# A change to a kernel

A Trainium2 kernel in raw Bass. Each change is traced through the code before it is run; then its result is given, and at the end why.

## The inputs

The reference program's inputs, by name, type and shape:

~~~text
x: float32 [3125, 64]
src: int32 [103125]
dst: int32 [103125]
edge_attr_16: float32 [103125, 16]
edge_attr_64: float32 [103125, 64]
edge_attr_9: float32 [103125, 9]
L0_gnn_W_in: float32 [64, 128]
L0_gnn_b_in: float32 [128]
L0_gnn_eW1: float32 [4, 256, 64]
L0_gnn_eb1: float32 [4, 64]
L0_gnn_eW2: float32 [4, 64, 64]
L0_gnn_eb2: float32 [4, 64]
L0_gnn_nW1: float32 [4, 192, 128]
L0_gnn_nb1: float32 [4, 128]
L0_gnn_nW2: float32 [4, 128, 128]
L0_gnn_nb2: float32 [4, 128]
L0_gnn_W_out: float32 [128, 64]
L0_gnn_b_out: float32 [64]
L1_gnn_Wq: float32 [64, 128]
L1_gnn_Cqk: float32 [64, 9, 128]
L1_gnn_Cv: float32 [64, 9, 128]
L1_gnn_k_w1: float32 [64, 64]
L1_gnn_k_b1: float32 [64]
L1_gnn_k_w2: float32 [64, 128]
L1_gnn_k_b2: float32 [128]
L1_gnn_v_w1: float32 [64, 64]
L1_gnn_v_b1: float32 [64]
L1_gnn_v_w2: float32 [64, 128]
L1_gnn_v_b2: float32 [128]
L1_gnn_W_out: float32 [128, 64]
L1_gnn_W_self: float32 [64, 64]
L1_gnn_gamma: float32 [64]
L1_gnn_beta: float32 [64]
L2_gnn_W1: float32 [144, 64]
L2_gnn_b1: float32 [64]
L2_gnn_W2: float32 [64, 64]
L2_gnn_b2: float32 [64]
L2_gnn_W3: float32 [128, 64]
L2_gnn_b3: float32 [64]
~~~

## The kernel

This version passes the check below. Parts that the changes do not touch are left out, as marked.

~~~python
from contextlib import ExitStack
import concourse.bass as bass
from concourse import mybir
ALU = mybir.AluOpType
ACT = mybir.ActivationFunctionType
AX = mybir.AxisListType
F32 = mybir.dt.float32
BF16 = mybir.dt.bfloat16
I32 = mybir.dt.int32
P = 128
N = 3125
NE = 103125
NB = -(-N // P)
NPAD = NB * P
W = 8
# ... lines 16 to 23 left out
GT = 4
GE = GT * P
PER = {"s": 1, "d": 1}
TILES = {o: groups(PER[o]) * PER[o] for o in "sd"}
G = TILES["d"] // GT
D = 64
# ... lines 30 to 32 left out
CH = 5
CHN = CH * P
HALF = CHN // 2
# ... lines 36 to 38 left out
A, S = 16, 9
H, HD = 8, 16
# ... lines 41 to 51 left out
KQ = 16
# ... lines 53 to 56 left out
PT = (NE + NB * NB * (P - 1)) // P
PT = -(-PT // W) * W
# ... lines 59 to 64 left out
class Signal:
    def __init__(self, nc, ctx, name):
        self.sem = ctx.enter_context(nc.semaphore("s_" + name))
        self.n = 0
    def at(self, ins, by=1):
        self.n += by
        ins.then_inc(self.sem, by)
# ... lines 72 to 74 left out
    def live(self, s):
        return not self.fixed or 0 <= self.t - s < self.n
    def has(self, s, lag):
        return not self.fixed or self.t - s - lag >= 0
    def i(self, s):
        return self.t - s if self.fixed else self.t * self.u + (self.j - s)
    def buf(self, s, n=2):
        return (self.j - s) % n
    def uses(self, s, n=2):
        return (self.t - s) // n + 1 if self.fixed else self.t * (self.u // n) + (self.j - s) // n + 1
def turns(eng, n, depth, lead, body, unroll=2):
    total = n + depth
    lead = -(-lead // unroll) * unroll
    loops = (n - 1 - lead) // unroll
    if loops < 2:
        lead, loops = total, 0
    for t in range(lead):
        body(Turn(n, unroll, t, t % unroll, True))
    if loops:
        with eng.Fori(lead // unroll, lead // unroll + loops) as r:
            for j in range(unroll):
                body(Turn(n, unroll, r, j, False))
        for t in range(lead + loops * unroll, total):
            body(Turn(n, unroll, t, t % unroll, True))
def build(nc, x_in, src_in, dst_in, ea16, ea64, ea9, L0_W_in, L0_b_in, L0_eW1, L0_eb1, L0_eW2, L0_eb2, L0_nW1,
# ... lines 100 to 102 left out
    with ExitStack() as ctx:
        signals = {}
        def sig(name):
            if name not in signals:
                signals[name] = Signal(nc, ctx, name)
            return signals[name]
        def sb(name, shape, dt=F32):
            return ctx.enter_context(nc.sbuf_tensor(name, shape, dt))
        def dram(name, shape, dt=F32):
            return nc.dram_tensor(name, shape, dt, kind="Internal").ap()
        PS = ctx.enter_context(nc.psum_tensor("psum", [P, 8 * 512], F32))
        bank = [PS[:, b * 512:(b + 1) * 512] for b in range(8)]
# ... lines 115 to 121 left out
        def step(ins):
            done.at(ins)
            dve.wait_ge(done.sem, done.n)
# ... lines 125 to 134 left out
        before = sb("before", [P, P])
# ... lines 136 to 163 left out
        def split_bias(row3, parts3, work):
            hi, mid, low, left = work
# ... lines 166 to 183 left out
        sq = sb("sq", [P, NB, D])
# ... lines 185 to 206 left out
        def tmp(name, shape, dt=F32):
            return pre.enter_context(nc.sbuf_tensor(name, shape, dt))
# ... lines 209 to 254 left out
        def ts(name, shape, dt=F32):
            return sorting.enter_context(nc.sbuf_tensor(name, shape, dt))
# ... lines 257 to 265 left out
        iota_ps, earlier = bank[2][:, 0:P], bank[2][:, P:2 * P]
# ... lines 267 to 424 left out
        def digits_of(k, s_):
# ... lines 426 to 428 left out
            dve.tensor_tensor(oh_lo[j][:], iota_ps.unsqueeze(1).broadcast_to([P, W, P]),
                              lo8[:, bass.ds(i * W, W)].unsqueeze(2).broadcast_to([P, W, P]), ALU.is_equal).then_inc(digits.sem, 1)
# ... lines 431 to 467 left out
            def turn(k):
                if k.live(0):
                    if k.has(0, 2):
                        dve.wait_ge(counted.sem, counted.n + k.i(0) - 1)
                    digits_of(k, 0)
# ... lines 473 to 477 left out
            def turn(k):
                if k.live(0):
                    i, j = k.i(0), k.buf(0)
                    pe.wait_ge(digits.sem, digits.n + i + 1)
                    pe.nop(nofuse=True)
                    for t in range(W):
                        ins = pe.matmul(bank[3][:, 0:NB], oh_lo[j][:, t, :], oh_hi[j][:, t, :], start=False, stop=True, skip_group_check=True)
                    ins.then_inc(counted.sem, 1)
# ... lines 486 to 494 left out
        def places_sp():
            def turn(k):
                if k.live(0):
                    i, j = k.i(0), k.buf(0)
                    if k.has(0, 2):
                        sp.wait_ge(turned_lo.sem, turned_lo.n + i - 1)
                        sp.nop(nofuse=True)
                    sp.dma_start(lo_bc[j][:], lorow[bass.ds(i * (W * P), W * P)].partition_broadcast(P)).then_inc(lo_in[j].sem, 16)
                    if k.has(0, 2):
                        sp.wait_ge(tie_set.sem, tie_set.n + i - 1)
                        sp.nop(nofuse=True)
                    sp.dma_start(node_bc[j][:], noderow[bass.ds(i * (W * P), W * P)].partition_broadcast(P)).then_inc(node_in[j].sem, 16)
# ... lines 507 to 509 left out
            def turn(k):
                if k.live(2):
                    i, j = k.i(2), k.buf(2)
                    pe.wait_ge(snapped.sem, snapped.n + i + 1)
                    pe.wait_ge(turned_lo.sem, turned_lo.n + i + 1)
                    if k.has(2, 1):
                        pe.wait_ge(picked.sem, picked.n + i * 3 - 2)
                    pe.nop(nofuse=True)
                    for t in range(W):
                        ins = pe.matmul(bank[5][:, t * NB:(t + 1) * NB], oh_loT[:, t * P:(t + 1) * P], snap[j][:, t * NB:(t + 1) * NB], start=True, stop=True)
                    ins.then_inc(gathered.sem, 1)
                if k.live(1):
                    i, j = k.i(1), k.buf(1)
                    pe.wait_ge(digits.sem, digits.n + i + 1)
                    if k.has(1, 1):
                        pe.wait_ge(snapped.sem, snapped.n + i)
                    pe.nop(nofuse=True)
                    pe.matmul(bank[4][:, 0:(W + 1) * NB], ident[:], snap[1 - j][:, W * NB:(W + 1) * NB].unsqueeze(1).broadcast_to([P, W + 1, NB]),
                              start=True, stop=True, skip_group_check=True)
                    for t in range(W):
                        ins = pe.matmul(bank[4][:, (t + 1) * NB:(W + 1) * NB], oh_lo[j][:, t, :],
                                        oh_hi[j][:, t, :].unsqueeze(1).broadcast_to([P, W - t, NB]), start=False, stop=True, skip_group_check=True)
                    ins.then_inc(prefixed.sem, 1)
            turns(pe, NT8, 2, 5, turn)
        def places_act():
            def turn(k):
                if k.live(1):
                    i, j = k.i(1), k.buf(1)
                    act.wait_ge(prefixed.sem, prefixed.n + i + 1)
                    if k.has(1, 2):
                        act.wait_ge(gathered.sem, gathered.n + i - 1)
                    act.copy(snap[j][:], bank[4][:, 0:(W + 1) * NB]).then_inc(snapped.sem, 1)
            turns(act, NT8, 2, 5, turn)
        def places_dve():
            def turn(k):
                if k.live(2):
# ... lines 546 to 554 left out
                    dve.tensor_tensor(pos8[:, bass.ds(i * W, W)], nrank[:], ties[j][:], ALU.add).then_inc(picked.sem, 1)
# ... lines 556 to 559 left out
                if k.live(1):
# ... lines 561 to 564 left out
                    dve.tensor_scalar(oh_loT[:], lo_bc[j][:], lane[:, 0:1], None, ALU.is_equal).then_inc(turned_lo.sem, 1)
                    if k.has(1, 1):
                        dve.wait_ge(tie_set.sem, tie_set.n + i)
                    dve.tensor_copy(nodec[:], node8[:, bass.ds(i * W, W)]).then_inc(column_set.sem, 1)
# ... lines 569 to 617 left out
        def transpose_nodes(src_t, dst_t):
# ... lines 619 to 627 left out
            def nodes_act():
                for i in range(NCH):
                    act.wait_ge(turned.sem, turned.n + i + 1)
                    act.copy(dst_t[:, i * CHN:(i + 1) * CHN], PS[0:D, i % 2 * 1024:i % 2 * 1024 + CHN]).then_inc(evicted.sem, 1)
# ... lines 632 to 683 left out
        def node_products(of, wide):
# ... lines 685 to 689 left out
            def products_dve():
                for i in range(NCH):
                    dve.wait_ge(product.sem, product.n + i + 1)
                    dve.tensor_tensor(
                        ptab[:, i * CH * D:(i + 1) * CH * D].rearrange("p (b f) -> p b f", f=D), out_of(i)[:, :, 0, :],
                        b1[:].unsqueeze(1).broadcast_to([P, CH, D]), ALU.add).then_inc(p_kept.sem, 1)
# ... lines 696 to 706 left out
            def products_act():
                for i in range(NCH):
# ... lines 709 to 711 left out
                    act.copy(rows_of[i % 2], out_of(i)[:, :, 1, :]).then_inc(evicted.sem, 1)
# ... lines 713 to 929 left out
        def pairs_pe(t):
# ... lines 931 to 969 left out
            if 0 <= u < NG16:
# ... lines 971 to 976 left out
                to = bank[4 + u % 2][:, 0:2 * W * NB]
# ... lines 978 to 988 left out
        whole, left = TILES["s"] // P, TILES["s"] % P
# ... lines 990 to 1058 left out
        def factor_act():
# ... lines 1060 to 1062 left out
            def turn(k):
# ... lines 1064 to 1076 left out
                if k.live(5):
# ... lines 1078 to 1082 left out
                    act.copy(eo[j][:, :, 0:OKV], PS[:, lo * 512:lo * 512 + EW * OKV].rearrange("p (t f) -> p t f", f=OKV)).then_inc(e_out.sem, 1)
# ... lines 1084 to 1089 left out
                if k.live(3):
# ... lines 1091 to 1094 left out
                    act.copy(einT[j][:], bank[0][0:D, 0:EW * P]).then_inc(e_turnT.sem, 1)
# ... lines 1096 to 1131 left out
        def net_buffers(of):
            stack = ctx.enter_context(ExitStack())
            def nb(name, shape, dt=F32):
                return stack.enter_context(nc.sbuf_tensor(f"{name}_{of}", shape, dt))
# ... lines 1136 to 1143 left out
        def edge_messages(o, local, feature=None, opening={}):
# ... lines 1145 to 1153 left out
            def messages_sp():
                def turn(k):
                    if k.live(0):
                        i, j = k.i(0), k.buf(0)
                        if k.has(0, 2):
                            sp.wait_ge(oht_set.sem, oht_set.n + i - 1)
                            sp.nop(nofuse=True)
                        sp.dma_start(kr[j][:], keyrow[o][bass.ds(i * (W * P), W * P)].partition_broadcast(P)).then_inc(keys_in[j].sem, 16)
                        if k.fixed and k.t == 2 and "sp" in opening:
                            opening["sp"]()
                        if feature:
                            if k.has(0, 2):
                                sp.wait_ge(fe_turned.sem, fe_turned.n + i - 1)
                                sp.nop(nofuse=True)
                            sp.dma_start(fe[j][:], slot_rows[:, bass.ds(i * (W * FD), W * FD)]).then_inc(feat_in[j].sem, 16)
                turns(sp, n, depth, lead, turn, AHEAD)
            def messages_pool():
                def turn(k):
                    if k.live(0):
                        i, j = k.i(0), k.buf(0, AHEAD)
                        pool.wait_ge(gi_set.sem, gi_set.n + i + 1)
                        if k.has(0, AHEAD):
                            pool.wait_ge(pre_done.sem, pre_done.n + i - (AHEAD - 1))
                        pool.nop(nofuse=True)
                        for c_ in range(W):
                            pool.indirect_dma_start(gx[j][:, c_, :], None, xr, bass.IndirectOffsetOnAxis(ap=gi[j][:, c_:c_ + 1], axis=0)).then_inc(rows_in[j].sem, 16)
                turns(pool, n, depth, lead, turn, AHEAD)
            def messages_pe():
                def turn(k):
# ... lines 1183 to 1209 left out
                    if k.live(4):
# ... lines 1211 to 1216 left out
                        for q in range(GT):
                            ins = pe.matmul(bank[2][:, q * P:(q + 1) * P], h1[:, q * P:(q + 1) * P], w2[:], start=False, stop=True,
                                            skip_group_check=True)
# ... lines 1220 to 1232 left out
            def messages_act():
                def turn(k):
                    if k.fixed and k.t == 5 and "act" in opening:
                        opening["act"]()
                    if k.live(4):
                        i, j = k.i(4), k.buf(4)
                        act.wait_ge(pre_turned.sem, pre_turned.n + i + 1)
                        if k.has(4, 1):
                            act.wait_ge(second.sem, second.n + i)
                        act.activation(h1[:], bank[1][:, :], ACT.Silu).then_inc(silu1.sem, 1)
                    if feature and k.live(3):
                        i, j = k.i(3), k.buf(3)
                        act.wait_ge(fe_turned.sem, fe_turned.n + i + 1)
                        if k.has(3, 1):
                            act.wait_ge(local_done.sem, local_done.n + i)
                        act.copy(feT[:], bank[4][0:4 * FD, 0:2 * P]).then_inc(fe_kept.sem, 1)
                    if k.live(4):
                        i, j = k.i(4), k.buf(4)
                        act.wait_ge(second.sem, second.n + i + 1)
                        if k.has(4, 2):
                            act.wait_ge(summed.sem, summed.n + i - 1)
                        act.activation(msg[j][:], bank[2][:, :], ACT.Silu).then_inc(silu2.sem, 1)
                turns(act, n, depth, lead, turn, AHEAD)
            def messages_dve():
                def turn(k):
                    if k.fixed and k.t == 7 and "dve" in opening:
                        opening["dve"]()
                    if k.live(0):
# ... lines 1261 to 1263 left out
                        dve.tensor_copy(gi[j][:], gidx[o][:, bass.ds(i * W, W)]).then_inc(gi_set.sem, 1)
                    if k.live(3):
# ... lines 1266 to 1269 left out
                        dve.tensor_scalar(oht[:], kr[j][:], lane[:, 0:1], None, ALU.is_equal).then_inc(oht_set.sem, 1)
                    if k.live(5):
# ... lines 1272 to 1274 left out
                        dve.tensor_tensor(
                            ohs[j][:], node_iota[:].unsqueeze(1).broadcast_to([P, W, P]),
                            key[o][:, bass.ds(i * W, W)].unsqueeze(2).broadcast_to([P, W, P]), ALU.is_equal).then_inc(oh_set.sem, 1)
# ... lines 1278 to 1330 left out
        def gather_p(i):
            bl = blocks_of(pe, "s", i)
            for t in range(W):
                ins = pe.matmul(bank[0][:, t * D:(t + 1) * D], oht[:, t * P:(t + 1) * P],
                                ptab[:, bass.ds(bl[t // PER["s"]] * D, D)], start=True, stop=True)
# ... lines 1336 to 1361 left out
        def node_stage(l, last):
# ... lines 1363 to 1365 left out
            next_ps = PS[:, 6 * 512:6 * 512 + CHN].rearrange("p (b k f) -> p b k f", b=CH, k=2)
            def stage_pe():
# ... lines 1368 to 1371 left out
                def first_of_two(i):
                    if i >= 2:
                        pe.wait_ge(z_silu.sem, z_silu.n + i - 1)
                    for k in range(2):
                        s_ = slice(i * CHN + k * HALF, i * CHN + (k + 1) * HALF)
                        to = bank[2 * (i % 2) + k][:, 0:HALF]
                        pe.matmul(to, m1a[:], hT[:, s_], start=True, stop=False)
                        ins = pe.matmul(to, m1b[:], aggT[:, s_], start=False, stop=True)
# ... lines 1380 to 1388 left out
                def products(i):
# ... lines 1390 to 1396 left out
                    for b in range(CH):
# ... lines 1398 to 1400 left out
                        else:
                            ins = pe.matmul(PS[:, 6 * 512 + b * P:6 * 512 + (b + 1) * P], h_, w1[:].rearrange("p k f -> p (k f)"), start=True, stop=True)
# ... lines 1403 to 1412 left out
            def stage_act():
                act.wait_ge(m_in.sem, m_in.n)
                def silu(i):
# ... lines 1416 to 1418 left out
                    of = PS[:, 2 * (i % 2) * 512:(2 * (i % 2) + 2) * 512].rearrange("p (k n) -> p k n", k=2)[:, :, 0:HALF]
                    act.activation(z1s[i % 2][:].rearrange("p (k n) -> p k n", k=2), of, ACT.Silu, bias=c1[:, 0:1]).then_inc(z_silu.sem, 1)
                def evict(i):
# ... lines 1422 to 1424 left out
                    act.copy(qsts[i % 2][:], next_ps[:, :, 1, :]).then_inc(evicted.sem, 1)
# ... lines 1426 to 1434 left out
            def stage_dve():
# ... lines 1436 to 1439 left out
                def h(i):
                    dve.wait_ge(z2_done.sem, z2_done.n + i + 1)
                    s_ = hT[:, i * CHN:(i + 1) * CHN].rearrange("p (k n) -> p k n", k=2)
                    dve.scalar_tensor_tensor(s_, halves(4), c2[:, 0:1], s_, ALU.add, ALU.add).then_inc(h_set.sem, 1)
                def keep(i):
                    dve.wait_ge(formed.sem, formed.n + i + 1)
                    dve.tensor_tensor(ptab[:, i * CH * D:(i + 1) * CH * D].rearrange("p (b f) -> p b f", f=D), next_ps[:, :, 0, :],
                                      b1[:].unsqueeze(1).broadcast_to([P, CH, D]), ALU.add).then_inc(p_kept.sem, 1)
                def add(i):
                    dve.wait_ge(formed.sem, formed.n + i + 1)
                    s_ = xn[:, i * CH:(i + 1) * CH, :]
                    dve.tensor_tensor(s_, s_, out_ps, ALU.add).then_inc(summed_up.sem, 1)
                    dve.wait_ge(summed_up.sem, summed_up.n + i + 1)
                    step(dve.tensor_tensor(s_, s_, b_out[:].unsqueeze(1).broadcast_to([P, CH, D]), ALU.add))
# ... lines 1454 to 1508 left out
        def chunk_banks(l):
            m = 0
            for h in range(2):
                ng = chunk_part(l, h)[1] // GT
# ... lines 1513 to 1515 left out
        def chunk_pe(l):
            pe.wait_ge(chunk_in.sem, chunk_in.n)
            kept = chunk_kept.n
            for m, h, g0, ng in chunk_banks(l):
# ... lines 1520 to 1522 left out
                for g in range(ng):
                    ins = pe.transpose(bank[4 + m % 4][0:GT * FD, g * P:(g + 1) * P],
                                       chunk[h][:, (g0 + g) * GT:(g0 + g + 1) * GT, :].rearrange("p t r -> p (t r)"), ident[:])
                chunk_turned.at(ins)
        def chunk_act(l):
            turned = chunk_turned.n - len(list(chunk_banks(l)))
            act.wait_ge(features_out.sem, features_out.n)
            for m, h, g0, ng in chunk_banks(l):
                act.wait_ge(chunk_turned.sem, turned + m + 1)
                chunk_kept.at(act.copy(turnedc[h][:, g0 * P:(g0 + ng) * P], bank[4 + m % 4][0:GT * FD, 0:ng * P]))
        def features_out_sp(l):
            sp.wait_ge(chunk_kept.sem, chunk_kept.n)
            sp.nop(nofuse=True)
            for h in range(2):
                t0, w = chunk_part(l, h)
                to = shT[:, t0 * P:(t0 + w) * P].rearrange("s (g t e) -> s t g e", t=GT, e=P)
                rows_out.at(sp.dma_start(slot_rows[:, t0 * FD:(t0 + w) * FD], chunk[h][:, 0:w, :].rearrange("p t r -> p (t r)")), 16)
                to_n = nodeT[1 + t0 * P:1 + (t0 + w) * P].rearrange("(a g t e) -> a t g e", a=1, t=GT, e=P)
                for t in range(GT):
                    features_out.at(sp.dma_start(to_n[:, t, :, :], turnedc[h][t * FD + F_NODE:t * FD + F_NODE + 1, 0:w // GT * P].rearrange("s (g e) -> s g e", e=P)), 16)
                    features_out.at(sp.dma_start(to[:, t, :, :], turnedc[h][t * FD + F_SH:t * FD + F_SH + S, 0:w // GT * P].rearrange("s (g e) -> s g e", e=P)), 16)
# ... lines 1544 to 1555 left out
        def t1(name, shape, dt=F32):
            return ctx1.enter_context(nc.sbuf_tensor(name, shape, dt))
# ... lines 1558 to 1604 left out
        def pair_scatter_pool(c):
# ... lines 1606 to 1609 left out
            pair_gone[j].at(pool.indirect_dma_start(
                pair_slots, bass.IndirectOffsetOnAxis(ap=pair_row[:, c:c + 1], axis=0), key["s"][:, c:c + 1], None,
                bounds_check=PT * P - 1, oob_is_err=False), 16)
# ... lines 1613 to 1625 left out
        sp.nop(nofuse=True)
# ... lines 1627 to 1634 left out
        def q_pe():
            for m in range(NY):
# ... lines 1637 to 1644 left out
                if m % 2 and i < NCH:
# ... lines 1646 to 1648 left out
                    for b in range(CH):
                        at = i % 2 * 1024 + b * P
                        ins = pe.matmul(PS[:, at:at + P], xT[:, i * CHN + b * P:i * CHN + (b + 1) * P], wq[:], start=True, stop=True)
                    ins.then_inc(product.sem, 1)
        def q_act():
            for i in range(NCH):
                act.wait_ge(product.sem, product.n + i + 1)
                at = i % 2 * 1024
                act.copy(qtab[:, i * CHN:(i + 1) * CHN], PS[:, at:at + CHN]).then_inc(evicted.sem, 1)
# ... lines 1658 to 1686 left out
        def t2(name, shape, dt=F32):
            return loop1.enter_context(nc.sbuf_tensor(name, shape, dt))
        gi1 = [t2(f"gi1{j}", [P, GT], I32) for j in range(2)]
        gx2 = [t2(f"gx2{j}", [P, GT, XW]) for j in range(AHEAD)]
        sh_last = [t2(f"sh_last{j}", [P, GT]) for j in range(2)]
        wkv = [t2(f"wkv{j}", [P, GT, WD]) for j in range(2)]
        shb = [t2(f"shb{j}", [P, KC, GE]) for j in range(2)]
        xT2 = [oh[:, j * GT:(j + 1) * GT, :].rearrange("p t e -> p (t e)") for j in range(2)]
        xa = [t2(f"xa{j}", [P, KC, GE]) for j in range(2)]
        oht1 = [oht[:, j * GE:(j + 1) * GE] for j in range(2)]
        kv = [t2(f"kv{j}", [P, GT, OKV]) for j in range(2)]
        qk = t2("qk", [P, GT, H * HD])
        att = [t2(f"att{j}", [P, GT * H]) for j in range(2)]
        join()
        names1 = (["gi1_set", "turned1", "xT_set", "xa_set", "sh_set", "gx_read", "q_here", "oht1_set", "qk_set", "att_set", "att_kept"]
                  + [f"{x}{p}" for x in ("main", "sum", "kv") for p in range(GT // 2)])
# ... lines 1703 to 1712 left out
        def logits_sp():
            def turn(k):
                if k.live(0):
                    i, j = k.i(0), k.buf(0)
                    upto(sp, "oht1_set", k, 0, 2)
                    sp.nop(nofuse=True)
                    sp.dma_start(kr[j][:, 0:GE], keyrow["d"][bass.ds(i * GE, GE)].partition_broadcast(P)).then_inc(keys_in1[j].sem, 16)
                    upto(sp, "xa_set", k, 0, 2)
                    sp.nop(nofuse=True)
                    for s_ in range(S - 1):
                        sp.dma_start(shb[j][s_ % 2 * D:(s_ % 2 + 1) * D, s_ // 2, :],
                                     shT[s_:s_ + 1, bass.ds(i * GE, GE)].rearrange("a n -> (a n)").partition_broadcast(D)).then_inc(feat_in1[j].sem, 16)
            turns(sp, G, depth1, lead1, turn, AHEAD)
        def logits_pool():
            def turn(k):
                if k.live(0):
                    i, j, r = k.i(0), k.buf(0), k.buf(0, AHEAD)
                    upto(pool, "gi1_set", k, 0)
                    upto(pool, "turned1", k, 0, AHEAD)
                    upto(pool, "gx_read", k, 0, AHEAD)
                    pool.nop(nofuse=True)
                    for t in range(GT):
                        pool.indirect_dma_start(gx2[r][:, t, :], None, xr2, bass.IndirectOffsetOnAxis(ap=gi1[j][:, t:t + 1], axis=0)).then_inc(rows_in1[r].sem, 16)
                    for c in range(SIDE * i, SIDE * (i + 1)):
                        pair_scatter_pool(c)
            pool.wait_ge(pair_set.sem, pair_set.n)
            turns(pool, G, depth1, G + depth1, turn, AHEAD)
            for c in range(SIDE * G, TW):
                pair_scatter_pool(c)
        def logits_pe():
# ... lines 1743 to 1753 left out
            def turn(k):
                main_x(k, 0)
                main_x(k, 1)
                if k.live(3):
                    i, j = k.i(3), k.buf(3)
                    upto(pe, "oht1_set", k, 3)
                    upto(pe, "qk_set", k, 3, 1)
                    pe.nop(nofuse=True)
                    bl = blocks_of(pe, "d", i, GT)
                    for t in range(GT):
                        ins = pe.matmul(bank[4][:, t * P:(t + 1) * P], oht1[j][:, t * P:(t + 1) * P], qtab[:, bass.ds(bl[t] * P, P)], start=True, stop=True)
                    ins.then_inc(s1["q_here"].sem, 1)
                if k.live(1):
                    i, j, r = k.i(1), k.buf(1), k.buf(1, AHEAD)
                    pe.wait_ge(rows_in1[r].sem, rows_in1[r].n + k.uses(1, AHEAD) * (16 * GT))
                    upto(pe, "xT_set", k, 1, 1)
                    pe.nop(nofuse=True)
                    for t in range(GT):
                        ins = pe.transpose(bank[0][0:D, t * P:(t + 1) * P], gx2[r][:, t, 0:D], ident[:])
                    ins.then_inc(s1["turned1"].sem, 1)
                main_x(k, 2)
                main_x(k, 3)
            turns(pe, G, depth1, lead1, turn, AHEAD)
        def logits_act():
            def turn(k):
                if k.live(4):
# ... lines 1780 to 1783 left out
                    act.dma_start(vtab[:, bass.ds(i * (GT * H * HD), GT * H * HD)].rearrange("p (t f) -> p t f", f=H * HD),
                                  kv[j][:, :, H * HD:OKV]).then_inc(v_out[j].sem, 16)
                if k.live(2):
# ... lines 1787 to 1790 left out
                    act.dma_start(wkv[j][:], wide_rows[:, bass.ds(i * GT, GT), :]).then_inc(wrows_in[j].sem, 16)
                if k.live(4):
# ... lines 1793 to 1795 left out
                    act.copy(attall[:, bass.ds(i * (GT * H), GT * H)], att[j][:]).then_inc(s1["att_kept"].sem, 1)
                if k.live(1):
# ... lines 1798 to 1800 left out
                    act.copy(xT2[j][0:D, :], bank[0][0:D, :])
                    act.copy(xT2[j][D:P, :], bank[0][0:D, :]).then_inc(s1["xT_set"].sem, 1)
            turns(act, G, depth1, lead1, turn, AHEAD)
        def logits_dve():
# ... lines 1805 to 1830 left out
            def turn(k):
                if k.live(0):
                    i, j = k.i(0), k.buf(0)
                    if k.has(0, 2):
                        r = k.buf(2, AHEAD)
                        dve.wait_ge(rows_in1[r].sem, rows_in1[r].n + k.uses(2, AHEAD) * (16 * GT))
                    dve.tensor_copy(gi1[j][:], gidx["d"][:, bass.ds(i * GT, GT)]).then_inc(s1["gi1_set"].sem, 1)
                factors(k, 1, 4)
                if k.live(4):
# ... lines 1840 to 1844 left out
                    dve.tensor_tensor(qk[:], kv[j][:, :, 0:H * HD], bank[4][:, :].rearrange("p (t f) -> p t f", t=GT), ALU.mult).then_inc(s1["qk_set"].sem, 1)
# ... lines 1846 to 1848 left out
                if k.live(3):
# ... lines 1850 to 1852 left out
                    dve.tensor_scalar(oht1[j], kr[j][:, 0:GE], lane[:, 0:1], None, ALU.is_equal).then_inc(s1["oht1_set"].sem, 1)
                if k.live(3):
                    i, j = k.i(3), k.buf(3)
                    dve.tensor_copy(sh_last[j][:], last_sh[:, bass.ds(i * GT, GT)]).then_inc(s1["sh_set"].sem, 1)
# ... lines 1857 to 1862 left out
            turns(dve, G, depth1, lead1, turn, AHEAD)
# ... lines 1864 to 1871 left out
        for j in range(AHEAD):
            rows_in1[j].n += 16 * GT * (G // AHEAD)
# ... lines 1874 to 1883 left out
        def t4(name, shape, dt=F32):
            return loop3.enter_context(nc.sbuf_tensor(name, shape, dt))
# ... lines 1886 to 1913 left out
        def rows1_act():
            for q in range(MQ // 4):
                act.wait_ge(rows_turned1.sem, rows_turned1.n + q + 1)
                act.copy(lrow[:, q * 4 * P:(q + 1) * 4 * P], bank[q % 4][:, :]).then_inc(rows_kept1.sem, 1)
# ... lines 1918 to 1930 left out
        def across(order):
            pe.wait_ge(done.sem, done.n)
            pe.nop(nofuse=True)
            for x in range(3):
                ins = pe.matmul(PS[0:1, 4 * 512 + x * P:4 * 512 + (x + 1) * P], ends[:, x:x + 1], ident[:], start=True, stop=True)
# ... lines 1936 to 1938 left out
            step(dve.tensor_copy(oht[0:1, 0:3 * P], PS[0:1, 4 * 512:4 * 512 + 3 * P]))
            for k in range(1, KQ):
                to, of = (k, k - 1) if order > 0 else (KQ - 1 - k, KQ - k)
                linked = to if order > 0 else of
                step(dve.tensor_tensor(ctmp[:], crow[:, :, of], erow[:, 2, :, of], ALU.add))
                step(dve.tensor_tensor(ctmp[:], ctmp[:], erow[:, 0, :, of], ALU.max))
                step(dve.tensor_tensor(crow[:, :, to], ctmp[:], erow[:, 1, :, linked], ALU.add))
# ... lines 1946 to 1960 left out
        def back1_dve():
            for q in range(MQ // 4):
                dve.wait_ge(back_turned.sem, back_turned.n + q + 1)
                for m in range(4):
                    a = by_tile[:, q * 4 + m, :, :]
                    ins = dve.tensor_tensor(a, a, bank[q % 4][:, m * P:(m + 1) * P].rearrange("p (h k) -> p h k", k=KQ), ALU.subtract)
                ins.then_inc(less_set.sem, 1)
        def exp_act():
            act.wait_ge(less_set.sem, less_set.n + MQ // 4)
            for c in range(4):
                part_ = attall[:, c * TILES["d"] * H // 4:(c + 1) * TILES["d"] * H // 4]
                act.activation(part_, part_, ACT.Exp).then_inc(ex_set.sem, 1)
# ... lines 1973 to 2001 left out
        def t3(name, shape, dt=F32):
            return loop2.enter_context(nc.sbuf_tensor(name, shape, dt))
# ... lines 2004 to 2015 left out
        def psum_of(j, t):
            b = 1 + 3 * j + t // 3
            return PS[:, b * 512 + t % 3 * AW:b * 512 + (t % 3 + 1) * AW]
        def sums_sp():
            def turn(k):
                if k.live(0):
                    i, r = k.i(0), k.buf(0, AHEAD)
                    upto(sp, "msg_set", k, 0, AHEAD)
                    sp.nop(nofuse=True)
                    sp.dma_start(v_in[r][:].rearrange("p t f -> p (t f)"), vtab[:, bass.ds(i * (W * H * HD), W * H * HD)]).then_inc(v_here[r].sem, 16)
            turns(sp, G2, depth2, lead2, turn, AHEAD)
        def sums_pe():
            def turn(k):
                if k.live(2):
                    i, j = k.i(2), k.buf(2)
                    upto(pe, "oh1_set", k, 2)
                    upto(pe, "msg_set", k, 2)
                    upto(pe, "exs", k, 2)
                    if k.has(2, 2):
                        pe.wait_ge(acc_set.sem, acc_set.n + (i - 1) * W)
                    pe.nop(nofuse=True)
                    for t in range(W):
                        ins = pe.matmul(psum_of(j, t), ohs2[j][:, t, :], msg1[j][:, t, :], start=True, stop=True)
                    ins.then_inc(s1["summed1"].sem, 1)
            turns(pe, G2, depth2, lead2, turn, AHEAD)
        def sums_act():
            def turn(k):
                if k.live(1):
                    i, j = k.i(1), k.buf(1)
                    upto(act, "summed1", k, 1, 2)
                    act.nop(nofuse=True)
                    act.copy(msg1[j][:, :, 0:H * (HD + 1)].rearrange("p t (h d) -> p t h d", h=H)[:, :, :, HD],
                             attall[:, bass.ds(i * (W * H), W * H)].rearrange("p (t h) -> p t h", h=H)).then_inc(s1["exs"].sem, 1)
            turns(act, G2, depth2, lead2, turn, AHEAD)
        def sums_dve():
            def turn(k):
                if k.live(1):
                    i, j, r = k.i(1), k.buf(1), k.buf(1, AHEAD)
                    upto(dve, "summed1", k, 1, 2)
                    dve.tensor_tensor(
                        ohs2[j][:], node_iota[:].unsqueeze(1).broadcast_to([P, W, P]),
                        key["d"][:, bass.ds(i * W, W)].unsqueeze(2).broadcast_to([P, W, P]), ALU.is_equal).then_inc(s1["oh1_set"].sem, 1)
                    dve.wait_ge(v_here[r].sem, v_here[r].n + k.uses(1, AHEAD) * 16)
                    dve.tensor_tensor(
                        msg1[j][:, :, 0:H * (HD + 1)].rearrange("p t (h d) -> p t h d", h=H)[:, :, :, 0:HD],
                        v_in[r][:].rearrange("p t (h d) -> p t h d", h=H),
                        attall[:, bass.ds(i * (W * H), W * H)].rearrange("p (t h) -> p t h", h=H).unsqueeze(3).broadcast_to([P, W, H, HD]),
                        ALU.mult).then_inc(s1["msg_set"].sem, 1)
                if k.live(3):
                    i, j = k.i(3), k.buf(3)
                    upto(dve, "summed1", k, 3)
                    dve.nop(nofuse=True)
                    for t, b in enumerate(blocks_of(dve, "d", i)):
                        a = (acc, acc_odd)[t % 2][:, bass.ds(b * AW, AW)]
                        if t >= 2 or k.has(3, 1):
                            dve.wait_ge(acc_set.sem, acc_set.n + i * W + t - 1)
                            dve.nop(nofuse=True)
                        dve.tensor_tensor(a, a, psum_of(j, t), ALU.add).then_inc(acc_set.sem, 1)
            turns(dve, G2, depth2, lead2, turn, AHEAD)
# ... lines 2075 to 2090 left out
        def update1_dve():
            step(dve.tensor_tensor(acc[:], acc[:], acc_odd[:], ALU.add))
            dve.tensor_copy(deg[:], av[:, :, AW - 1])
            for i in range(NCH):
# ... lines 2095 to 2099 left out
                for b in range(CH):
                    ins = dve.tensor_tensor(
                        upd[:, b * P:(b + 1) * P].rearrange("p (h d) -> p h d", h=H), a4[:, b, :, 0:HD],
                        den[:, b * H:(b + 1) * H].unsqueeze(2).broadcast_to([P, H, HD]), ALU.mult)
# ... lines 2104 to 2109 left out
        def update1_pe():
            for i in range(NCH):
# ... lines 2112 to 2115 left out
                for b in range(CH):
                    ins = pe.transpose(PS[:, b * P:(b + 1) * P], upd[:, b * P:(b + 1) * P], ident[:])
# ... lines 2118 to 2126 left out
        def update1_act():
            for i in range(NCH):
# ... lines 2129 to 2131 left out
                act.copy(updT[:], PS[:, 0:CHN]).then_inc(evicted.sem, 1)
# ... lines 2133 to 2148 left out
        step(dve.tensor_tensor(att_o[:], att_o[:], mu[:].unsqueeze(1).broadcast_to(across), ALU.subtract))
        step(dve.tensor_scalar(att_o[:, NB - 1, :], att_o[:, NB - 1, :], real[:, 0:1], None, ALU.mult))
        step(dve.tensor_tensor(sq[:], att_o[:], att_o[:], ALU.mult))
        step(dve.tensor_reduce(part[:], sq[:].rearrange(by_f), AX.X, ALU.add))
# ... lines 2153 to 2161 left out
        step(dve.tensor_tensor(att_o[:], att_o[:], part[:].unsqueeze(1).broadcast_to(across), ALU.mult))
        step(dve.tensor_tensor(att_o[:], att_o[:], beta[:].unsqueeze(1).broadcast_to(across), ALU.add))
        step(dve.tensor_tensor(xn[:], xn[:], att_o[:], ALU.add))
        layernorm(xn)
        ctx1.close()
        net, gi, gx, msg, h1, pre_s, aggT, ohs = net_buffers("l2")
        fe = [sb(f"fe{j}", [P, W * FD]) for j in range(2)]
        feT = sb("feT", [4 * FD, 2 * P])
        qst_c = sb("qst_c", [P, CH, D])
        dinv = sb("dinv", [P, NB])
        some = sb("some", [P, NB])
        pair_val = sb("pair_val", [P, PT])
        pair_int = sb("pair_int", [P, PT], I32)
        pair_from, pair_to = sb("pair_from", [P, PT]), sb("pair_to", [P, PT])
# ... lines 2176 to 2182 stand in the diff
        zero_b = sb("zero_b", [1, 512], BF16)
        step(dve.memset(aggT[:], 0.0))
        transpose_nodes(xn, xT)
        node_products(xT, w1n)
        def degrees():
            dve.memset(zero_b[:], 0.0)
            dve.tensor_scalar(some[:], deg[:], 0.0, None, ALU.is_gt)
            var_done.at(dve.tensor_scalar(dinv[:], deg[:], 1.0, None, ALU.max))
            act.wait_ge(var_done.sem, var_done.n)
            sd_done.at(act.activation(dinv[:], dinv[:], ACT.Sqrt))
# ... lines 2193 to 2195 left out
        def gather_p_features(i):
            bl = blocks_of(pe, "d", i)
            for c_ in range(2):
                for half in range(2):
                    at = (2 * c_ + half) * P
                    pe.matmul(bank[0][:, at:at + P], feT[:, c_ * P:(c_ + 1) * P], w1e[half],
                              start=at == 0, stop=True, skip_group_check=True)
            for t in range(W):
                ins = pe.matmul(bank[0][:, t * D:(t + 1) * D], oht[:, t * P:(t + 1) * P],
                                ptab[:, bass.ds(bl[t // PER["d"]] * D, D)], start=False, stop=True, skip_group_check=True)
# ... lines 2206 to 2213 left out
        def pairs_split_dve():
            dve.wait_ge(pair_in.sem, pair_in.n)
            for val, whole_, high, low in ((pair_val, pair_int, pair_from, pair_to), (blk_val, blk_int, blk_from, blk_to)):
                bits = 7 if val is pair_val else 10
                step(dve.tensor_copy(whole_[:], val[:]))
                if bits == 7:
                    step(dve.tensor_scalar(pair_val[:].bitcast(I32), whole_[:], bits, None, ALU.logical_shift_right))
                    step(dve.tensor_copy(high[:], pair_val[:].bitcast(I32)))
                    step(dve.tensor_scalar(whole_[:], whole_[:], P - 1, None, ALU.bitwise_and))
                    step(dve.tensor_copy(low[:], whole_[:]))
# ... lines 2224 to 2231 stand in the diff
        def update2_dve():
            def bias(i):
                dve.wait_ge(product.sem, product.n + i + 1)
                dve.tensor_tensor(qs[i % 2][:], bank[i % 2][:, 0:CH * D].rearrange("p (b f) -> p b f", f=D),
                                  b3[:].unsqueeze(1).broadcast_to([P, CH, D]), ALU.add).then_inc(biased.sem, 1)
            def add(i):
                dve.wait_ge(silu_done.sem, silu_done.n + i + 1)
                s_ = xn[:, i * CH:(i + 1) * CH, :]
                step(dve.tensor_tensor(s_, s_, qs[i % 2][:], ALU.add))
            bias(0)
# ... lines 2242 to 2251 left out
                    pe.matmul(o, xT[:, mine], w3a, start=True, stop=False)
                    ins = pe.matmul(o, aggT[:, mine], w3b, start=False, stop=True)
                ins.then_inc(product.sem, 1)
        def update2_act():
            for i in range(NCH):
                act.wait_ge(biased.sem, biased.n + i + 1)
                act.activation(qs[i % 2][:], qs[i % 2][:], ACT.Silu).then_inc(silu_done.sem, 1)
        update2_dve()
        update2_pe()
        update2_act()
# ... lines 2262 to 2347 stand in the diff
        result.at(sp.dma_start(out[0:(NB - 1) * P, :].rearrange("(b p) f -> p b f", p=P), xn[:, 0:NB - 1, :]), 16)
        result.at(sp.dma_start(out[(NB - 1) * P:N, :], xn[0:N - (NB - 1) * P, NB - 1, :]), 16)
        sp.wait_ge(result.sem, result.n)
        sp.nop(nofuse=True)
        join()
IN = ["x", "src", "dst", "edge_attr_16", "edge_attr_64", "edge_attr_9",
      "L0_gnn_W_in", "L0_gnn_b_in", "L0_gnn_eW1", "L0_gnn_eb1", "L0_gnn_eW2", "L0_gnn_eb2", "L0_gnn_nW1",
      "L0_gnn_nb1", "L0_gnn_nW2", "L0_gnn_nb2", "L0_gnn_W_out", "L0_gnn_b_out", "L1_gnn_Wq", "L1_gnn_Cqk",
      "L1_gnn_Cv", "L1_gnn_k_w1", "L1_gnn_k_b1", "L1_gnn_k_w2", "L1_gnn_k_b2", "L1_gnn_v_w1", "L1_gnn_v_b1",
# ... lines 2357 to 2372 left out
~~~

## The check

Each version is built for the chip and then run in the instruction-level simulator with its race detector on. The run must end, and the outputs must be finite and agree with the reference within bounds. A version can fail by a data race, a semaphore race, a deadlock, NaN or inf, wrong values, a read of memory that it has not written, or a refusal by the build. The simulator fills memory that was never written with NaN and refuses most reads of bytes that still belong to an earlier tile. The race detector takes semaphore waits and drains, with what follows from them, as order. Queue order serves between TensorE's matmuls and transposes, except in the row-tile case below; on another engine it does not order a compute instruction's write after an earlier compute instruction's read, whatever the distance. It also counts as data races, when nothing orders them, two engines on one PSUM bank and 32-partition quadrant, reads included; two matmuls from different row tiles of one tiling mode into one bank and quadrant; and two Pool instructions in which different Q7 cores both read or both write the same 16 partitions, the cores being counted from each operand's start partition. A wait on an engine's compute instruction covers its earlier compute instructions. Most reads of SBUF or PSUM bytes last written under another tensor's name are refused, padding included.

## Change 1, to the kernel above

~~~diff
--- before.py
+++ after.py
@@ -2176,7 +2176,7 @@
         blk_val = sb("blk_val", [1, PT])
         blk_int = sb("blk_int", [1, PT], I32)
         blk_from, blk_to = sb("blk_from", [1, PT], I32), sb("blk_to", [1, PT], I32)
-        x_parts = sb("x_parts", [P, 3, NB * D], BF16)
+        x_parts = sb("x_parts", [P, NB, 3, D], BF16)
         from_hot = [sb(f"from_hot{j}", [P, W, P], BF16) for j in range(2)]
         to_hot = [sb(f"to_hot{j}", [P, W, P], BF16) for j in range(2)]
         links = [sb(f"links{j}", [P, W, P], BF16) for j in range(2)]
@@ -2224,8 +2224,8 @@
                 else:
                     step(dve.tensor_scalar(high[:], whole_[:], 1023, None, ALU.bitwise_and))
                     step(dve.tensor_scalar(low[:], whole_[:], bits, None, ALU.logical_shift_right))
-                    step(dve.tensor_scalar(high[:], high[:], D, None, ALU.mult))
-                    step(dve.tensor_scalar(low[:], low[:], D, None, ALU.mult))
+                    step(dve.tensor_scalar(high[:], high[:], 3 * D, None, ALU.mult))
+                    step(dve.tensor_scalar(low[:], low[:], 2 * D, None, ALU.mult))
         edge_messages("d", gather_p_features, feature=True, opening={"chunk": degrees, "sp": pairs_in_sp, "dve": pairs_split_dve})
         biased, silu_done = sig("biased"), sig("silu_done")
         qs = [qst, qst_c]
@@ -2262,86 +2262,97 @@
         for x in (product, biased, silu_done):
             x.n += NCH
         layernorm(xn)
-        cv3 = PS[:, 0:NB * D].rearrange("p (b f) -> p b f", f=D)
+        cv3 = PS[:, 0:NB * 2 * D].rearrange("p (b k f) -> p b k f", k=2, f=D)
         dinv_b = dinv[:].unsqueeze(2).broadcast_to([P, NB, D])
         meet()
-        n3 = PT // W
-        names3 = ("from_set", "to_set", "linked", "link_kept", "applied")
-        from_set, to_set, linked, link_kept, applied = (sig(x) for x in names3)
-        parts_set = sig("parts_set")
-        depth3, lead3 = 3, 4
+        n3, U = PT // W, W // 2
+        hots_set, linked, link_kept, applied = sig("hots_set"), sig("linked"), sig("link_kept"), sig("applied")
+        parts_set, cols_set = sig("parts_set"), sig("cols_set")
+        depth3, lead3 = 2, 4
         def conv_parts_dve():
             flat = "p b f -> p (b f)"
             left = ptab[:]
+            left3 = left.rearrange("p (b f) -> p b f", f=D)
             step(dve.tensor_tensor(sq[:], xn[:], dinv_b, ALU.mult))
-            step(dve.tensor_copy(x_parts[:, 0, :], sq[:].rearrange(flat)))
-            step(dve.tensor_tensor(left, sq[:].rearrange(flat), x_parts[:, 0, :], ALU.subtract))
-            step(dve.tensor_copy(x_parts[:, 1, :], left))
-            parts_set.at(dve.tensor_tensor(x_parts[:, 2, :], left, x_parts[:, 1, :], ALU.subtract))
+            step(dve.tensor_copy(x_parts[:, :, 0, :], sq[:]))
+            step(dve.tensor_tensor(left3, sq[:], x_parts[:, :, 0, :], ALU.subtract))
+            step(dve.tensor_copy(x_parts[:, :, 1, :], left3))
+            parts_set.at(dve.tensor_tensor(x_parts[:, :, 2, :], left3, x_parts[:, :, 1, :], ALU.subtract))
         def conv_dve():
             def turn(k):
                 if k.live(0):
                     i, j = k.i(0), k.buf(0)
                     if k.has(0, 2):
-                        dve.wait_ge(linked.sem, linked.n + i - 1)
+                        dve.wait_ge(linked.sem, linked.n + (i - 1) * U)
                     dve.tensor_tensor(
                         from_hot[j][:], node_iota[:].unsqueeze(1).broadcast_to([P, W, P]),
-                        pair_from[:, bass.ds(i * W, W)].unsqueeze(2).broadcast_to([P, W, P]), ALU.is_equal).then_inc(from_set.sem, 1)
+                        pair_from[:, bass.ds(i * W, W)].unsqueeze(2).broadcast_to([P, W, P]), ALU.is_equal)
                     dve.tensor_tensor(
                         to_hot[j][:], node_iota[:].unsqueeze(1).broadcast_to([P, W, P]),
-                        pair_to[:, bass.ds(i * W, W)].unsqueeze(2).broadcast_to([P, W, P]), ALU.is_equal).then_inc(to_set.sem, 1)
+                        pair_to[:, bass.ds(i * W, W)].unsqueeze(2).broadcast_to([P, W, P]), ALU.is_equal).then_inc(hots_set.sem, 1)
             turns(dve, n3, depth3, lead3, turn)
+        def link_at(u):
+            return PS[:, 7 * 512 + u % 2 * 2 * P:7 * 512 + (u % 2 + 1) * 2 * P]
         def conv_pe():
-            for b in range(4):
+            for b in range(7):
                 pe.matmul(bank[b][:, :], zero_b[0:1, 0:P], zero_b[:], start=True, stop=True, skip_group_check=True)
             pe.wait_ge(parts_set.sem, parts_set.n)
-            def blocks(row_, i):
+            pe.nop(nofuse=True)
+            x_flat = x_parts[:].rearrange("p b k f -> p (b k f)")
+            def blocks(row_, i, most):
                 return nc.values_load_multi_w_load_instructions(
-                    row_[0:1, bass.ds(i * W, W)], engines=[pe.engine], min_val=0, max_val=(NB - 1) * D,
+                    row_[0:1, bass.ds(i * W, W)], engines=[pe.engine], min_val=0, max_val=most,
                     skip_runtime_bounds_check_because="a tile's blocks are clamped to the last block")[1]
+            def turn(k):
+                if k.live(2):
+                    of, to = blocks(blk_from, k.i(2), (NB - 1) * 3 * D), blocks(blk_to, k.i(2), (NB - 1) * 2 * D)
+                for q in range(U):
+                    if k.live(1):
+                        i, j = k.i(1), k.buf(1)
+                        if q == 0:
+                            pe.wait_ge(hots_set.sem, hots_set.n + i + 1)
+                        if q >= 2 or k.has(1, 1):
+                            pe.wait_ge(link_kept.sem, link_kept.n + i * U + q - 1)
+                        pe.nop(nofuse=True)
+                        for t in range(2):
+                            ins = pe.matmul(link_at(q)[:, t * P:(t + 1) * P], from_hot[j][:, 2 * q + t, :], to_hot[j][:, 2 * q + t, :],
+                                            start=True, stop=True)
+                        ins.then_inc(linked.sem, 1)
+                    if k.live(2):
+                        i, j = k.i(2), k.buf(2)
+                        if q == 0:
+                            pe.wait_ge(link_kept.sem, link_kept.n + (i + 1) * U)
+                            pe.nop(nofuse=True)
+                        for t in (2 * q, 2 * q + 1):
+                            pe.matmul(PS[:, bass.ds(to[t], 2 * D)], links[j][:, t, :], x_flat[:, bass.ds(of[t], 2 * D)],
+                                      start=False, stop=True, skip_group_check=True)
+                            ins = pe.matmul(PS[:, D:][:, bass.ds(to[t], D)], links[j][:, t, :], x_flat[:, 2 * D:][:, bass.ds(of[t], D)],
+                                            start=False, stop=True, skip_group_check=True)
+                        ins.then_inc(applied.sem, 1)
+            turns(pe, n3, depth3, lead3, turn)
+        def conv_act():
             def turn(k):
                 if k.live(1):
                     i, j = k.i(1), k.buf(1)
-                    pe.wait_ge(from_set.sem, from_set.n + i + 1)
-                    pe.wait_ge(to_set.sem, to_set.n + i + 1)
-                    if k.has(1, 2):
-                        pe.wait_ge(link_kept.sem, link_kept.n + i - 1)
-                    pe.nop(nofuse=True)
-                    for t in range(W):
-                        at = (4 + 2 * j) * 512 + t * P
-                        ins = pe.matmul(PS[:, at:at + P], from_hot[j][:, t, :], to_hot[j][:, t, :], start=True, stop=True)
-                    ins.then_inc(linked.sem, 1)
-                if k.live(3):
-                    i, j = k.i(3), k.buf(3)
-                    pe.wait_ge(link_kept.sem, link_kept.n + i + 1)
-                    pe.nop(nofuse=True)
-                    of, to = blocks(blk_from, i), blocks(blk_to, i)
-                    for t in range(W):
-                        for part_ in range(3):
-                            ins = pe.matmul(PS[:, bass.ds(to[t], D)], links[j][:, t, :], x_parts[:, part_, bass.ds(of[t], D)],
-                                            start=False, stop=True, skip_group_check=True)
-                    ins.then_inc(applied.sem, 1)
-            turns(pe, n3, depth3, lead3, turn)
-        def conv_act():
-            def turn(k):
-                if k.live(2):
-                    i, j = k.i(2), k.buf(2)
-                    act.wait_ge(linked.sem, linked.n + i + 1)
-                    if k.has(2, 2):
-                        act.wait_ge(applied.sem, applied.n + i - 1)
-                    at = (4 + 2 * j) * 512
-                    act.copy(links[j][:, 0:GT, :], PS[:, at:at + 512].rearrange("p (t e) -> p t e", e=P))
-                    act.copy(links[j][:, GT:W, :], PS[:, at + 512:at + 1024].rearrange("p (t e) -> p t e", e=P)).then_inc(link_kept.sem, 1)
+                    for q in range(U):
+                        act.wait_ge(linked.sem, linked.n + i * U + q + 1)
+                        if k.has(1, 2):
+                            act.wait_ge(applied.sem, applied.n + (i - 2) * U + q + 1)
+                        act.copy(links[j][:, 2 * q:2 * q + 2, :], link_at(q).rearrange("p (t e) -> p t e", e=P)).then_inc(link_kept.sem, 1)
             turns(act, n3, depth3, lead3, turn)
         conv_parts_dve()
         conv_dve()
         conv_pe()
         conv_act()
-        for x in names3:
-            sig(x).n += n3
+        hots_set.n += n3
+        cols_set.n += 2 * n3
+        for x in (linked, link_kept, applied):
+            x.n += n3 * U
+        cv_sb = sq[:]
         dve.wait_ge(applied.sem, applied.n)
-        cv_sb = sq[:]
-        step(dve.tensor_tensor(cv_sb, cv3, dinv_b, ALU.mult))
+        step(dve.tensor_copy(cv_sb, cv3[:, :, 0, :]))
+        step(dve.tensor_tensor(cv_sb, cv_sb, cv3[:, :, 1, :], ALU.add))
+        step(dve.tensor_tensor(cv_sb, cv_sb, dinv_b, ALU.mult))
         step(dve.tensor_tensor(xn[:], xn[:], cv_sb, ALU.add))
         layernorm(xn)
         result = sig("keys_out")
~~~

### Trace

**1. The hunks in order.**
- `x_parts` goes from `[P, 3, NB*D]` to `[P, NB, 3, D]` BF16, the same bytes.
- `pairs_split_dve` scales `high` by `3 * D` and `low` by `2 * D`.
- `cv3` is now `PS[:, 0:NB*2*D]` with a `k` axis.
- `from_set` and `to_set` merge into `hots_set`. `cols_set` is new. U = W // 2 = 4, `depth3` = 2.
- `conv_parts_dve` writes strided parts.
- `conv_dve` waits `linked.n + (i-1)*U` and increments only after `to_hot`.
- `link_at(u)` gives 256 columns of bank 7.
- `conv_pe` zeroes banks 0 to 6, then interleaves link units with apply units.
- `conv_act` copies per unit.
- The tail advances the counts by `n3` or `n3*U` and sums both halves of `cv3`.

**2. Sizes and offsets.** NB = ceil(3125/128) = 25, so `cv3` covers 25·128 = 3200 fp32 columns. That is banks 0 to 5 whole and columns 0 to 127 of bank 6. Each `to` is 128·b, and its 128 outputs sit inside one bank, since four such blocks fill 512 columns. The third-part matmul goes to `PS[:, D:]` at `to`, so columns 128b+64 to 128b+127, also inside the bank. `of` is 192·b: 128 columns from there are parts 0 and 1, and `x_flat[:, 2 * D:]` at 192b is part 2. At b = 24, 4608+128 = 4736 and 128+4608+64 = 4800 stay within 4800. Values sum as part0 in k=0 and part1+part2 in k=1, and the tail adds them. The numbers are consistent.

**3. Accumulation bits.** Banks 0 to 6 each take `start=True, stop=True` over 512 columns from `zero_b`, so every column used by the apply matmuls is zero with its bit set. Bank 7 takes only `start=True` link matmuls. The second link matmul of a unit clears bank 7's bits but not its data, and nothing accumulates there. `start=True` does no harm.

**4. Parts.** `step` waits after each of the first four instructions. The fifth reads `left3` and part 1, both settled by `step`, and increments `parts_set`. PE waits on `parts_set.n` and then issues a nop. `zero_b` is written in `degrees`, ahead of the `var_done` increment on the same engine. The zero matmuls precede the parts wait, but `meet()` stands before them, as it did for banks 0 to 3. Its body is left out.

**5. One-hot slots.** In `conv_dve`, slot j at trip i was last read by link units of trip i-2. The wait `linked.n + (i-1)*U` at i = 2 asks for 4, which is all four units of trip 0. The `from_hot` write has no increment of its own, but `hots_set` rides on the later `to_hot` write and a wait on an engine's compute instruction covers its earlier compute instructions. PE waits `hots_set.n + i + 1` at q = 0. It closes on both slots.

**6. `links` slots.** ACT writes unit q of `links[j]` at trip i, after `applied.n + (i-2)*U + q + 1`. At i = 2, q = 0 this is 1, the unit of trip 0 that read `links[0][:, 0:2, :]`. PE applies trip i after `link_kept.n + (i+1)*U`, which at i = 0 is 4. Both directions of the SBUF slot are ordered.

**7. Can the waits cycle?** Turn 1 has link trip 0: q = 0 and 1 need no copy, q = 2 needs `link_kept` 1, q = 3 needs 2. ACT needs only `linked` 1 to 4 and no `applied`. Turn 2 has link trip 1 and apply trip 0: q = 0 asks for `link_kept` 1·4+0-1 = 3, then the apply asks for 4, both reachable. Turn 3, link trip 2: copy (2,0) wants `applied` 1, from turn 2. No cycle. In a middle trip the same pattern holds, and at the last turn only apply runs.

**8. Bank 7: which engine is in it when?** `link_at(0)` is columns 3584 to 3839 and `link_at(1)` is 3840 to 4095. Both are bank 7, all 128 partitions, so all four quadrants. The halves are disjoint in columns, but that does not settle it. The Trainium skill's PSUM page says that a TensorE write and a ScalarE read in one bank and quadrant at the same time collide, disjoint columns included.

First trip, i = 0:
- PE q = 0: writes half 0, `linked` becomes 1. No `link_kept` wait.
- ACT q = 0: `act.wait_ge(linked.sem, linked.n + i * U + q + 1)` passes at 1, so the copy reads half 0 of bank 7.
- PE q = 1: `if q >= 2 or k.has(1, 1)`. In this fixed turn k.t = 1, `has(1, 1)` is 1-1-1 = -1 ≥ 0, false. There is no wait, and the matmuls write half 1 of bank 7.

Does anything order the copy of unit 0 against the matmuls of unit 1? `pe.nop(nofuse=True)` waits for nothing on ACT. The copy waits only for `linked` 1, and PE's next wait on ACT comes at q = 2. They are unordered.

**9. Is it only the first trip?** At i = 5, q = 3, PE waits `link_kept.n + 20 + 2` = 22, meaning copies of units 0 to 21 done, unit 21 being q = 1. The copy of unit 22 (q = 2) can be reading bank 7 while PE writes unit 23. Every unit m waits for the copy of m-2 and never of m-1. In turn 2, the apply wait at q == 0 for `link_kept` 4 comes after the q = 0 link matmuls, so it covers the earlier copies against q = 1 but not copy m-1 against the link matmuls of q = 0 itself. The removed code put trip j's links at banks `4 + 2 * j` and `5 + 2 * j`, so two trips never shared a bank.

**10. Remaining places.** `cols_set` is never incremented or waited on; its count advance changes nothing printed. `hots_set.n += n3` and the `n3 * U` sums match the increments. The tail waits on `applied` for all units before DVE reads banks 0 to 6. Each tail instruction takes only one PSUM tensor. Values at the DVE integer multiply reach 4608, exact in fp32.

**11. Weighing.** The arithmetic, slots and progress hold. The two halves of bank 7 form a double buffer between PE and ACT inside a single bank, with copy m-1 and link matmul m unordered on every schedule and already at units 0 and 1. The race detector counts exactly that pair, so a data race on PSUM bank 7 is forecast.

Verdict before the run: it fails with a data race (chance of passing: 3 in 100).

### Result

The version failed with a data race.

~~~text
PsumBankConflict: PSUM bank conflict (core 0): Activation READ(psum) and the earlier PE WRITE(psum) both use PSUM bank 7, partitions 0-31, and nothing orders them: the earlier instruction is PE instruction #26100 and engine Activation is only synchronized with PE instructions through #26098.
Prior Instruction I-51090 :  PE Matmult out=[dt.float32@psum_set+3968:[[4096, 128], [1, 128]]] in=[dt.bfloat16@to_hot0_set+384:[[1024, 128], [1, 128]], dt.bfloat16@from_hot0_set+384:[[1024, 128], [1, 128]]] start_tensor_calc=True stop_tensor_calc=True tile_size=(128, 128) tile_position=(0, 0)  update:S[s_linked]++1
Current Instruction I-52733 : ACT TensorCopy wait:S[s_linked]>=1 out=[dt.bfloat16@links0_set:[[1024, 128], [1, 256]]] in=[dt.float32@psum_set+3584:[[4096, 128], [1, 256]]]  update:S[s_link_kept]++1
~~~

## Trying a fix

Step 8 found it: the Matmult writing `psum_set+3968` is unit 1's second matmul, the ACT read at 3584 is unit 0's copy, both in bank 7. Banks 0 to 6 hold sums, so no second bank is free; link unit m must wait for copy m-1.

~~~diff
--- before.py
+++ after.py
@@ -2312,6 +2312,6 @@
                         if q == 0:
                             pe.wait_ge(hots_set.sem, hots_set.n + i + 1)
-                        if q >= 2 or k.has(1, 1):
-                            pe.wait_ge(link_kept.sem, link_kept.n + i * U + q - 1)
+                        if q >= 1 or k.has(1, 1):
+                            pe.wait_ge(link_kept.sem, link_kept.n + i * U + q)
                         pe.nop(nofuse=True)
                         for t in range(2):
~~~

Link unit m now waits for `link_kept` m, so every earlier copy has left bank 7 before PE writes it; the copy still waits for `linked`. Copy m-1 needs only link unit m-1 and an apply unit from an earlier turn, so no cycle forms. Apply matmuls use banks 0 to 6 and may overlap copies. The counts still match `n3 * U`. A hidden fault in the register loads or left-out lines remains the main risk. Chance of passing: 88 in 100.

The patched version passed the check.

The run confirms that ordering link unit m behind copy m-1 ends the conflict, in the simulator, since the patched version was not run on a chip. It cures the fault: both accesses stay, now ordered. It gives up the overlap of a copy with the next link unit, so the halves of `link_at` no longer work as a double buffer. Apply units may still run beside copies.

## Why change 1 failed

The deciding rule stands on the Trainium skill's PSUM page and in the check: two engines in one bank and quadrant conflict when nothing orders them, disjoint columns included.

Before the change, trips took turns on two pairs of banks, and ACT waited for a whole trip's matmuls before its copies. So the neighbouring trip's matmuls were in other banks.

A chip is harmed too when the accesses overlap: the page records `PSUM_COLLISION`, status 1004 and wrong read data.

The trace in hindsight. The forecast was right, by the right cause. Step 8 decided it, at units 0 and 1; step 9 carried it on, and its 22 at i = 5, q = 3 recounts as 20 + 3 - 1.

Step 9 is false in "so two trips never shared a bank": j alternates, so trips 0 and 2 both used banks 4 and 5, kept apart by ACT's wait on `linked` and PE's on `link_kept.n + i - 1`. Step 10 is false in "Each tail instruction takes only one PSUM tensor": the first two read `cv3`, the later ones none. Step 1 is false in "The tail advances the counts by `n3` or `n3*U`": `cols_set.n` advances by `2 * n3`, which changes nothing, since nothing printed waits on `cols_set`.

Step 4 rested on the left-out body of `meet()`. The patched version keeps the zeroing, parts, slots and tail sums and passes, which supports steps 2 to 6 and the rest of step 10 in the simulator. It also ran to the end with a stricter wait in the same place, which supports step 7's claim that the looser waits form no cycle.

To carry over. When a change lets two engines work in one PSUM bank and 32-partition quadrant, check each access of one against every access of the other there, and not only against those to the same columns: disjoint columns do not separate the engines, so a wait must. Here that meant checking each link unit against the copy of the unit just before it.
